# A change to a kernel

A Trainium2 kernel in raw Bass. Each change is traced through the code before it is run; then its result is given, and at the end why.

## The inputs

From the reference program:

~~~python
kernel_name = 'mk_adj_resnorm_d4_adj_r2_af9d91'
~~~

The reference program's inputs, by name, type and shape:

~~~text
x: float32 [64, 128, 128]
adj: float32 [64, 128, 128]
L0_gnn_W_rel: float32 [128, 128]
L0_gnn_b_rel: float32 [128]
L0_gnn_W_root: float32 [128, 128]
L0_gnn_ln_gamma: float32 [128]
L0_gnn_ln_beta: float32 [128]
L1_gnn_w_se: float32 [3, 128]
L1_gnn_b_se: float32 [3]
L1_gnn_conv1_w: float32 [128, 128, 1]
L1_gnn_bn1_g: float32 [128]
L1_gnn_bn1_b: float32 [128]
L1_gnn_bn1_m: float32 [128]
L1_gnn_bn1_v: float32 [128]
L1_gnn_conv2_w: float32 [128, 128, 17]
L1_gnn_bn2_g: float32 [128]
L1_gnn_bn2_b: float32 [128]
L1_gnn_bn2_m: float32 [128]
L1_gnn_bn2_v: float32 [128]
L1_gnn_w_msg: float32 [128, 128]
L1_gnn_b_msg: float32 [128]
L1_gnn_w_ih: float32 [384, 256]
L1_gnn_b_ih: float32 [384]
L1_gnn_w_hh: float32 [384, 128]
L1_gnn_b_hh: float32 [384]
L2_gnn_W0: float32 [256, 128]
L2_gnn_b0: float32 [256]
L2_gnn_W1: float32 [128, 256]
L2_gnn_b1: float32 [128]
L3_gnn_eps: float32 [1]
L3_gnn_W1: float32 [128, 256]
L3_gnn_b1: float32 [256]
L3_gnn_W2: float32 [256, 128]
L3_gnn_b2: float32 [128]
~~~

## The kernel

This version passes the check below. Parts that the changes do not touch are left out, as marked.

~~~python
from contextlib import ExitStack
import numpy as np
import concourse.bass as bass
from concourse import mybir
F32 = mybir.dt.float32
U32 = mybir.dt.uint32
ALU = mybir.AluOpType
ACT = mybir.ActivationFunctionType
X = mybir.AxisListType.X
B, N, D = 64, 128, 128
LEAF = 16
NL = N // LEAF
LQ = NL // 2
LEVELS = (32, 64, 128)
PANELS = ((0, 2), (2, 4)) + tuple((b0, 8) for b0 in range(6, N - 2, 8))
TILES = 4
SWEEPS = 40
GROUPS, STAGES = 4, 10
TURNS = ((0,), (1,), (2, 3))
FG = 16
ROOT_ITERS = 5
SEARCH = ROOT_ITERS - 1
GB = 16
EPS = 2.0 ** -24
ROWS = ("w_keep", "w_new", "e_keep", "e_new", "pole", "weight", "z")
PLANES = (["ident", "iota", "above", "own", f"cut{LEVELS[0]}"] + [f"block{s}" for s in LEVELS]
          + [f"{n}{s}" for s in LEVELS for n in ("diag", "super")] + [f"upper{s}" for s in range(7)])
def planes():
    r, c = np.arange(N)[:, None], np.arange(N)[None, :]
    out = {"ident": r == c, "iota": c + 0 * r, "above": c > r, "own": r // 2 % 4 == c}
    for s in LEVELS:
        out[f"block{s}"] = r // s == c // s
        out[f"diag{s}"], out[f"super{s}"] = c == r % s, c == r % s - 1
        out[f"cut{s}"] = c == (r // s) * s + s // 2 - 1 + (r % s >= s // 2)
    for s in range(7):
        h = 1 << s
        out[f"upper{s}"] = (r // (2 * h) == c // (2 * h)) & (r % (2 * h) < h) & (c % (2 * h) >= h)
    return np.stack([out[n] for n in PLANES], 1).astype(np.float32)
def leaf_consts():
    i = np.arange(LEAF)
    eye = np.eye(LEAF, dtype=np.float32)
    row = np.concatenate([i, i - 100, eye.ravel(), eye[::-1].ravel()]).astype(np.float32)
    return np.broadcast_to(row, (128, row.size)).copy()
class Steps:
    def __init__(self, eng, sem):
        self.eng, self.sem, self.n = eng, sem, 0
    def __call__(self, ins):
        self.n += 1
        ins.then_inc(self.sem, 1)
        self.eng.wait_ge(self.sem, self.n)
        return ins
    def go(self, ins):
        self.n += 1
        ins.then_inc(self.sem, 1)
        return self.n
    def after(self, count):
        self.eng.wait_ge(self.sem, count)
    def rewind(self):
        self.eng.sem_clear(self.sem)
        self.n = 0
def graph_net(nc, args, outs):
    ctx = ExitStack()
    with ctx:
        def sb(name, shape, dt=F32):
            return ctx.enter_context(nc.sbuf_tensor(name, shape, dt))
        def sem(name):
            return ctx.enter_context(nc.semaphore(name))
        def scratch(name, shape):
            return nc.dram_tensor(name, shape, F32, kind="Internal").ap()
# ... lines 70 to 82 left out
        psum = ctx.enter_context(nc.psum_tensor("psum", [128, 8, 512], F32))
        pl = {n: plane[:, i, :] for i, n in enumerate(PLANES)}
        ident = pl["ident"]
        def over(ap, count, axis=1):
            ap = ap.unsqueeze(axis)
            shape = list(ap.shape)
            shape[axis] = count
            return ap.broadcast_to(shape)
        iota_g = pl["iota"][0:B, :]
        HALF = N // 2
        adj_h, adjT_h = (big_b[:, k * HALF * N:(k + 1) * HALF * N].rearrange("p (i j) -> p i j", j=N) for k in range(2))
        PAIRS = 2 * 8
        AW = N + PAIRS
        SLOTS = B if TILES == 1 else 128
        SPAN, OWNED, MW = 128 // TILES, B // TILES, SLOTS // TILES
        a_at = 0
        def carve(*shape):
            nonlocal a_at
            size = int(np.prod(shape))
            flat = big_a[:, a_at:a_at + size]
            a_at += size
            names = " ".join("abcd"[:len(shape)])
            return flat.rearrange(f"p ({names}) -> p {names}", **dict(zip("abcd", shape)))
# ... lines 106 to 108 left out
        PER = 16 // TILES
# ... lines 110 to 113 left out
        VR = 8
# ... lines 115 to 125 left out
        def lane(*shape):
            nonlocal lane_at
            size = int(np.prod(shape))
            flat = big_b[:, lane_at:lane_at + size]
            lane_at += size
            names = " ".join("abcd"[:len(shape)])
            return flat.rearrange(f"p ({names}) -> p {names}", **dict(zip("abcd", shape)))
        RUNS = LQ * LEAF
        l_arr = lane(3, LQ, LEAF)
        l_tri = lane(2, LQ, LEAF)
        l_z = lane(LQ, LEAF, LEAF)
        l_by, l_to = (l_z[:, 2 * n:2 * n + 2].rearrange("p a (b i) c -> p (a b i c)", i=LEAF).rearrange("p (i q e) -> p i q e", i=LEAF, q=LQ)
                      for n in range(2))
        l_t = lane(10, LQ, LEAF)
        l_sq = lane(2 * RUNS + LQ)
        l_root = lane(2 * RUNS + LQ)
        l_cs = lane(2, LQ, LEAF)
        l_s = lane(48, LQ)
        l_out = lane(LEAF, LQ, 8)
        l_n = lane(LQ, LEAF + 1)
        l_two, l_dmask, l_sbit = lane(LQ, LEAF), lane(LQ, LEAF), lane(LQ, LEAF)
        l_keep = sb("l_keep", [128, RUNS])
        vt = sb("vt", [N, B, N])
        left, right = vt[:, 0:16, :], vt[:, 16:32, :]
        v_a, v_b, v_u, v_s = (vt[:, 32 + 8 * n:40 + 8 * n, :].rearrange("p a b -> p (a b)") for n in range(4))
        cols = sb("cols", [N, 8, B])
        g_d = sb("g_d", [B, N])
        g_z = sb("g_z", [B, N])
        g_ds = sb("g_ds", [B, N])
        g_zs = sb("g_zs", [B, N])
        g_on = sb("g_on", [B, N])
        g_rank = sb("g_rank", [B, N])
        g_rows = sb("g_rows", [B, len(ROWS), N])
        g_dall = sb("g_dall", [B, N])
        g_onout = sb("g_onout", [B, N])
        sc_t = sb("sc_t", [128, 8, NL // 2])
        rank_c = sb("rank_c", [N, GB])
# ... lines 163 to 165 left out
        vloop = sem("vector_loop_step")
# ... lines 167 to 175 left out
        def S(name):
            if name not in all_sem:
                all_sem[name] = sem(name)
            return all_sem[name]
        block = ctx.enter_context(nc.Block())
        A = args
# ... lines 182 to 219 left out
        def v_tridiagonal(v, st, lp):
# ... lines 221 to 229 left out
            XR = x_rows[0:SLOTS]
            own = pl["own"][0:SLOTS, 0:4]
            V = v_rows[0:SLOTS]
            P, T = past[0:SLOTS], terms[0:SLOTS]
# ... lines 234 to 379 left out
        def v_leaves(v, st, lp):
# ... lines 381 to 419 left out
            BY_Y, BY_GAM, TO_TINY, TO_SUM, TO_SHIFTED, TO_COUPLED, TO_SEED = 1, 2, 2, 3, 4, 5, 6
            IS_P, IS_R, IS_INVERSE, IS_NUM = 2, 3, 4, 6
# ... lines 422 to 427 left out
            G = kept(l_by, BY_GAM)
            ns, ns_b, ush = l_n[:, :, 1:], l_n[:, :, 0:LEAF], l_n[:, :, 1:]
            t9 = t16(9)
            d16, e16, b16 = l_arr[:, 0], l_arr[:, 1], l_arr[:, 2]
            for tile, x in ((l_by[:, :, :, :], 0.0), (l_to[:, :, :, :], 0.0), (l_out[:, :, :, :], 0.0), (l_n[:, :, :], 0.0), (l_two, 0.0), (l_sbit, 0.0), (run2(0), 0.0), (run2(1), 0.0),
                            (l_keep[:, :], 1.0), (sq[:, 0], 1.0), (sq[:, 1], 0.0), (root_of[:, 0], 1.0), (root_of[:, 1], 0.0),
                            (sq_two, 1.0), (root_two, 1.0), (t16(0), 0.0), (v_s, 0.0), (l_cs[:, 0], 1.0), (l_cs[:, 1], 0.0), (l_t[:, 4:8], 0.0), (ct, 0.0), (same, 0.0)):
                n_set = st.go(v.memset(tile, x))
            st.after(n_set)
            st(v.memset(l_keep[:, 0::LEAF], 0.0))
            for tile, x in ((l_by[:, :, :, 3], 1.0), (l_to[:, :, :, 0], 1.0), (l_to[:, :, :, TO_TINY], 1e-36)):
                n_set = st.go(v.memset(tile, x))
            st.after(n_set)
            rows_of = lambda ap: ap.rearrange("p (q r k) -> p q r k", q=LQ, r=LEAF)
            each_row = lambda k: over(l_cs[:, k, :, ::-1], LEAF, 2)
            v.sem_inc(S("rotated"), 1)
            def rotate(src, dst, expanded):
                lp(v.tensor_tensor(rows_of(v_u), rows_of(src), each_row(0), ALU.mult))
                v.wait_ge(S("rotated"), expanded)
                lp(v.tensor_tensor_scan(dst, v_s, v_u, 0.0, ALU.mult, ALU.add))
                lp.go(v.tensor_tensor(rows_of(v_u), rows_of(src), each_row(1), ALU.mult))
                lp.after(lp.n)
                lp(v.tensor_tensor(rows_of(src)[:, :, :, dn], rows_of(dst)[:, :, :, dn], each_row(0)[:, :, :, up], ALU.mult))
                lp(v.tensor_tensor(rows_of(dst)[:, :, :, dn], rows_of(src)[:, :, :, dn], rows_of(v_u)[:, :, :, up], ALU.add))
            v_front_start(v, st)
            tmp, mask, off = l_cs, l_t[:, 4:6], t16(6)
            def rotation_start(run, at):
                if at == 0:
                    lp.go(v.reciprocal(fa, root_two))
                elif at == 1:
                    lp.go(v.tensor_scalar(tmp, root_of, 1e-30, None, ALU.max))
                elif at == 2:
                    lp.go(v.tensor_scalar(mask[:, 0], run, 0.5, None, ALU.mult))
                elif at == 3:
                    lp.go(v.reciprocal(tmp[:, 0], tmp[:, 0]))
                elif at == 4:
                    lp.go(v.reciprocal(tmp[:, 1], tmp[:, 1]))
                elif at == 5:
                    lp.go(v.tensor_scalar(mask[:, 1], l_sbit, -1.0, 0.5, ALU.mult, ALU.add))
                elif at == 6:
                    lp.go(v.tensor_tensor(fa, fa, sq_two, ALU.mult))
            def rotation_alone(run):
                lp(v.tensor_tensor(mask[:, 1], mask[:, 1], run, ALU.mult))
                lp(v.tensor_tensor(tmp, tmp, sq, ALU.mult))
                lp(v.tensor_tensor(tmp, tmp, root_of, ALU.add))
                lp(v.tensor_tensor(tmp, tmp, mask, ALU.mult))
                lp(v.tensor_tensor(fa, fa, root_two, ALU.add))
                lp(v.reciprocal(fa, fa))
                lp(v.tensor_scalar(ft1, fa, 2.0, None, ALU.mult))
                lp(v.scalar_tensor_tensor(ft0, fa, 2.0, ct, ALU.mult, ALU.mult))
                lp(v.tensor_tensor(c_two, ft0, ft1, ALU.add))
                lp(v.tensor_tensor(s_two, ft0, ft1, ALU.subtract))
                lp(v.tensor_tensor(c_two, c_two, same, ALU.mult))
                lp(v.tensor_tensor(s_two, s_two, same, ALU.mult))
                lp(v.tensor_tensor(c_two, ft0, c_two, ALU.subtract))
                lp(v.tensor_tensor(s_two, s_two, ft1, ALU.add))
                lp(v.tensor_tensor(s_two, s_two, fl2, ALU.mult))
                lp(v.copy_predicated(tmp[:, 0], l_two.bitcast(U32), per(c_two)))
                lp(v.copy_predicated(tmp[:, 1], l_two.bitcast(U32), per(s_two)))
                lp(v.tensor_scalar(off, run, -1.0, 1.0, ALU.mult, ALU.add))
                lp(v.tensor_tensor(tmp[:, 0], tmp[:, 0], off, ALU.add))
                v.sem_inc(S("rotations_ready"), 1)
            def behind_scan(oh, run_before, i):
                if i == 14:
                    lp.go(v.tensor_tensor(rt, t1, roots[:, 0, :], ALU.add))
# ... lines 493 to 521 left out
                elif i == 1:
                    lp.go(v.tensor_tensor(e16, e16, t16(5), ALU.mult))
            def behind_reciprocal(run, run_before, i):
                if i == 14:
                    lp.go(v.reciprocal(ra, roots[:, 1, :]))
# ... lines 527 to 556 left out
                elif i == 1:
                    lp.go(v.copy_predicated(d16[:, :, up], l_two.bitcast(U32)[:, :, dn], per(dhigh)[:, :, dn]))
            def behind_quotients(run, oh, run_before, i):
                if i == 14:
                    lp.go(v.tensor_tensor(mask[:, 1], mask[:, 1], run_before, ALU.mult))
# ... lines 562 to 568 left out
                elif i == 10:
                    lp.go(v.scalar_tensor_tensor(el, ra, 0.5, el_b, ALU.mult, ALU.mult))
                    lp.go(v.tensor_scalar(two, cnt, 1.0, None, ALU.is_equal))
                elif i == 9:
                    lp.go(v.tensor_scalar(nt, two, -1.0, 1.0, ALU.mult, ALU.add))
# ... lines 574 to 576 left out
                    lp.go(v.tensor_tensor(t0, rc, rb, ALU.subtract))
                elif i == 6:
                    lp.go(v.tensor_tensor(t16(7)[:, :, up], l_dmask[:, :, up], l_dmask[:, :, dn], ALU.max))
                elif i == 5:
                    lp.go(v.tensor_scalar(sq_two, cs, 1.0, None, ALU.add))
                elif i == 2:
                    v.sem_inc(S("rotations_ready"), 1)
                elif i == 1:
                    lp.go(v.tensor_tensor(t16(4), oh, per(sig), ALU.mult))
            def sweep(group, u):
                root_done = lambda n: group * (2 * STAGES) + (2 * u + N - 1 + n)
                run, oh = run2(u % 2), t16(8)
                lp.go(v.tensor_scalar(t16(1), e16, 2.0 ** 48, None, ALU.mult))
                lp(v.tensor_tensor(t16(0)[:, :, dn], d16[:, :, dn], d16[:, :, up], ALU.mult))
                lp(v.scalar_tensor_tensor(t16(0), t16(0), -1.0, t16(0), ALU.mult, ALU.max))
                lp(v.tensor_tensor(ns, t16(0), t16(1), ALU.is_lt))
                lp(v.tensor_tensor(t16(2), ns, ns_b, ALU.is_gt))
                lp.go(v.tensor_tensor(e16, e16, ns, ALU.mult))
                lp(v.tensor_tensor_scan(t16(3).rearrange("p q i -> p (q i)"), l_keep[:, :], t16(2).rearrange("p q i -> p (q i)"), 0.0, ALU.mult, ALU.add))
                lp(v.scalar_tensor_tensor(run, t16(3), 1.0, ns, ALU.is_equal, ALU.mult))
                lp(v.tensor_tensor(oh, t16(2), run, ALU.mult))
                lp.go(v.tensor_tensor(l_t[:, 4:7], l_arr[:, :], over(oh, 3, 1), ALU.mult))
                lp.go(v.tensor_tensor(t16(7)[:, :, dn], oh[:, :, dn], d16[:, :, up], ALU.mult))
                lp(v.memset(t16(7)[:, :, L1:LEAF], 0.0))
                lp(v.tensor_reduce(at4, l_t[:, 4:8], X, ALU.add))
                lp.go(v.tensor_tensor(df, dl1, dl, ALU.subtract))
                lp.go(v.tensor_scalar(under[:, 1, :], e2, 1e-30, None, ALU.max))
                lp.go(v.tensor_tensor(kept(l_to, TO_SUM)[:, :, up], e16[:, :, dn], run[:, :, dn], ALU.mult))
                lp(v.scalar_tensor_tensor(kept(l_to, TO_COUPLED)[:, :, up], e16[:, :, dn], -1.0, run[:, :, dn], ALU.mult, ALU.mult))
                lp(v.scalar_tensor_tensor(q_, df, 0.25, df, ALU.mult, ALU.mult))
                v.scalar_tensor_tensor(under[:, 0, :], e2, 1e-30, q_, ALU.max, ALU.add).then_inc(root_wanted, 1)
                lp.go(v.tensor_scalar(t9, d16, 1e-36, None, ALU.mult))
                lp.go(v.scalar_tensor_tensor(adf, df, -1.0, df, ALU.mult, ALU.max))
                lp.go(v.scalar_tensor_tensor(t2, df, 0.0, bl, ALU.is_equal, ALU.mult))
                lp.go(v.tensor_tensor(sm, dl, dl1, ALU.add))
                lp(v.tensor_tensor(dfl, df, fl2, ALU.mult))
                lp.go(v.scalar_tensor_tensor(sg, df, 0.0, t2, ALU.is_ge, ALU.subtract))
                lp.go(v.tensor_scalar(sg1, sm, 0.0, 2.0, ALU.is_ge, ALU.mult))
                lp(v.tensor_scalar(sg2, dfl, 0.0, 2.0, ALU.is_ge, ALU.mult))
                lp.go(v.tensor_scalar(sg, sg, 2.0, -1.0, ALU.mult, ALU.add))
                lp.go(v.tensor_scalar(sg1, sg1, -1.0, None, ALU.add))
                lp.go(v.tensor_scalar(sg2, sg2, -1.0, None, ALU.add))
                lp(v.tensor_scalar(el_b, bl, -2.0, 1.0, ALU.mult, ALU.add))
                lp(v.scalar_tensor_tensor(e2s, e2, -2.0, sg, ALU.mult, ALU.mult))
                v_front_slot(v, lp, group, u, "first")
                rotate((v_a, v_b)[u % 2], (v_b, v_a)[u % 2], group * STAGES + (u + 1))
                v.wait_ge(root_ready, root_done(1))
                run_before = run2(1 - u % 2)
                n_c = lp.go(v.reciprocal(t1, roots[:, 0, :]))
                lp.go(v.tensor_tensor(dr, adf, roots[:, 0, :], ALU.add))
                rotation_start(run_before, 0)
                lp.after(n_c)
                n_c = lp.go(v.tensor_tensor(t1, t1, under[:, 0, :], ALU.mult))
                rotation_start(run_before, 1)
                lp.after(n_c)
                n_c = lp.go(v.tensor_tensor(t2, t1, dr, ALU.add))
                rotation_start(run_before, 2)
                lp.after(n_c)
                n_c = lp.go(v.reciprocal(t2, t2))
                rotation_start(run_before, 3)
                lp.after(n_c)
                n_c = lp.go(v.tensor_tensor(t2, t2, e2s, ALU.mult))
                rotation_start(run_before, 4)
                lp.after(n_c)
# ... lines 641 to 669 left out
                n_u = lp.n
                lp.go(v.tensor_tensor(t16(3), sq[:, 1], kept(l_out, IS_R), ALU.mult))
                lp.after(n_u)
                lp.go(v.copy_predicated(ush, oh.bitcast(U32), t16(4)))
                n_s = lp.go(v.tensor_tensor(l_sbit[:, :, dn], t16(2)[:, :, up], b16[:, :, dn], ALU.not_equal))
                lp.after(n_s)
                lp.go(v.copy_predicated(e16, l_dmask.bitcast(U32), t16(3)))
                lp.go(v.tensor_tensor(t16(5), ush, G, ALU.add))
                n_s = lp.go(v.tensor_tensor(t16(6), t16(2), l_sbit, ALU.not_equal))
                lp.after(n_s)
                lp.go(v.copy_predicated(d16, t16(7).bitcast(U32), t16(5)))
                lp(v.copy_predicated(b16, l_dmask.bitcast(U32), t16(6)))
                v_front_slot(v, lp, group, u, "third")
                lp.rewind()
            with v.Fori(0, GROUPS) as group:
                for u in range(STAGES):
                    sweep(group, u)
            rotate(v_a, v_b, SWEEPS + 1)
            v.wait_ge(root_ready, SWEEPS * 2 + N - 1)
            for at in range(7):
                rotation_start(run2(1), at)
                lp.after(lp.n)
            rotation_alone(run2(1))
            rotate(v_b, v_a, SWEEPS + 2)
            lp(v.tensor_copy(l_z[:, :, ::-1, :], rows_of(v_a).rearrange("p q r k -> p q k r")))
            lp.rewind()
            v.sem_inc(leaves_ready, 1)
        WIDE = GB * N
        GS = tuple(WIDE // s for s in LEVELS)
        NSOLVE = tuple(B // g for g in GS)
        SOLVES = tuple(sum(NSOLVE[:i]) for i in range(len(LEVELS)))
        PAIR = tuple(min(2, n) for n in NSOLVE)
        NPAIR = tuple(n // h for n, h in zip(NSOLVE, PAIR))
        PAIRED = tuple(sum(NPAIR[:i]) for i in range(len(LEVELS)))
        NBATCH = B // GB
        slot = lambda big, i: big[:, i * WIDE:(i + 1) * WIDE]
# ... lines 706 to 717 left out
        def v_level_rows(v, st, lp, lev):
# ... lines 719 to 754 left out
            def side(count):
                nonlocal at_b
                at_b += count
                return big_b[:, at_b - count:at_b]
# ... lines 759 to 802 left out
            R = {n: blocks(g_rows[:, i, :]) for i, n in enumerate(ROWS)}
# ... lines 804 to 947 left out
        NODE_COLS = (("rank", lambda: g_rank[:, :]), ("pole", lambda: g_rows[:, ROWS.index("pole"), :]),
                     ("weight", lambda: g_rows[:, ROWS.index("weight"), :]), ("on", lambda: g_onout[:, :]),
                     ("d", lambda: g_dall[:, :]))
        def v_level_merge(v, st, lp, lev):
# ... lines 952 to 973 left out
            with v.Fori(0, NPAIR[lev]) as i:
                cb = lambda n: col[n][:, bass.ds(i * width, width)]
                loaded = 16 * sum(NSOLVE[x] * (N // LEVELS[x]) for x in range(lev)) + 16 * nb
                def deflation(h):
                    v.wait_ge(S("scan_rows_in"), i * (16 * nb * halves) + (loaded + 16 * nb * h))
                    lp(v.tensor_tensor(mt, new_r, allg(diag_c), ALU.mult))
                    lp(v.tensor_tensor_scan(m_r, row_tiles[:, 0, :], m_t, 0.0, ALU.mult, ALU.add))
                    lp(v.tensor_tensor(mr, mr, ekeep_r, ALU.mult))
                    lp(v.tensor_tensor(mt, enew_r, allg(super_c), ALU.mult))
                    lp(v.tensor_tensor(keep_r, mr, mt, ALU.add))
                    v.sem_inc(S("deflate_ready"), 1)
# ... lines 985 to 1006 left out
                def invert(of=mt):
                    hb, qb = blk // 2, blk // 4
                    lo, hi = of[:, :, 0:hb], of[:, :, hb:]
                    two, rtwo = mr[:, :, 0:hb], mr[:, :, hb:]
                    four_, rlow = mr[:, :, hb + qb:], mr[:, :, hb:hb + qb]
                    lp(v.tensor_tensor(two, lo, hi, ALU.mult))
                    lp(v.tensor_tensor(four_, two[:, :, 0:qb], two[:, :, qb:], ALU.mult))
                    lp(v.reciprocal(four_, four_))
                    lp(v.tensor_tensor(rlow, four_, two[:, :, qb:], ALU.mult))
                    lp(v.tensor_tensor(four_, four_, two[:, :, 0:qb], ALU.mult))
                    lp(v.tensor_tensor(two, rtwo, hi, ALU.mult))
                    lp(v.tensor_tensor(rtwo, rtwo, lo, ALU.mult))
                def products(h):
                    lp(v.tensor_tensor(mt, diff[h], perp(eta, h), ALU.subtract))
                    invert()
                    return v.tensor_tensor(mt, wx[h], mr, ALU.mult)
                def sums(h):
                    lp(products(h))
                    return lp.go(v.tensor_reduce(mine(fe, h), mt, X, ALU.add))
                def quadratic(nth, exact):
# ... lines 1027 to 1030 left out
                    lp(v.scalar_tensor_tensor(t0, t1, 4.0, t0, ALU.mult, ALU.add))
                    v.tensor_scalar(qx, t0, 1e-30, None, ALU.max).then_inc(root_wanted, 1)
                    lp.go(v.tensor_scalar(below, bb, 0.0, None, ALU.is_lt))
                    lp.go(v.tensor_scalar(away, bb, 0.0, None, ALU.is_ge))
# ... lines 1035 to 1087 left out
                for it in range(SEARCH):
# ... lines 1089 to 1091 left out
                    if halves == 2:
                        v.tensor_scalar(mine(eta_neg, 1), mine(eta, 1), -1.0, None, ALU.mult).then_inc(S("guess_ready"), 1)
                        products(0).then_inc(S("product_ready"), 1)
                        v.wait_ge(S("product_ready"), turn(1))
                        v.tensor_tensor(slope, mt, mr, ALU.mult).then_inc(S("product_ready"), 1)
# ... lines 1097 to 1130 left out
                for h in both:
# ... lines 1132 to 1135 left out
                    lp(v.tensor_reduce(mine(t0, h), mr, X, ALU.add))
                v.tensor_scalar(qx, t0, 1e-30, None, ALU.max).then_inc(root_wanted, 1)
                lp(v.tensor_tensor(dy, org, eta, ALU.add))
                lp(v.tensor_tensor(dy, dy, on, ALU.mult))
                lp(v.tensor_tensor(cb("dn"), cb("d"), dy, ALU.add))
# ... lines 1141 to 1193 left out
        FB = 4
# ... lines 1195 to 1197 left out
        WF = FG * N
# ... lines 1199 to 1225 left out
        at = 0
        def wcut(width):
            nonlocal at
            at += width
            return wsb[:, at - width:at]
# ... lines 1231 to 1238 left out
        PB = lambda b, n=N: psum[:, b, :].rearrange("p (g n) -> p g n", g=FB)
# ... lines 1240 to 1258 left out
        def v_front_start(v, st):
            v.wait_ge(S("tri_ps"), 1)
            st(v.tensor_copy(tau_k[:, :], psum[:, 3, 0:B]))
            st(v.tensor_scalar(tau_neg[:, :], tau_k[:, :], -1.0, None, ALU.mult))
            v.wait_ge(S("weights_in"), WEIGHT_DMAS * 16)
            v.wait_ge(S("cleared"), 3)
            st(v.tensor_tensor(b_g[:, 0:256], b_g[:, 0:256], b_hh, ALU.add))
            v.sem_inc(S("front_ready"), 1)
            v.sem_inc(S("x2_stored"), 64)
        def v_scale(v, lp, nth):
            v.wait_ge(S("deviation"), nth)
            lp(v.reciprocal(f_ln[:, 3, :], f_ln[:, 2, :]))
            v.tensor_tensor(f_ln[:, 4, :], f_ln[:, 1, :], f_ln[:, 3, :], ALU.mult).then_inc(S("scale_ready"), 1)
        def v_residual(v, i, b):
            v.wait_ge(S("conv_ps"), i * 4 + (b + 1))
            v.scalar_tensor_tensor(four_flat(f_x1, b), psum[:, 4 + b, :], 0.0, four_flat(f_x, b), ALU.max, ALU.add).then_inc(S("x1_ready"), 1)
        def v_attend(v, i, b):
            v.wait_ge(S("e_ready"), i * 4 + (b + 1))
            v.wait_ge(S("adj_in"), i * 64 + 64)
            v.tensor_tensor(fours(f_e, b), fours(f_e, b), fours(f_adjT, b), ALU.mult).then_inc(S("at_ready"), 1)
        def v_conv_sum(v, i, b):
            v.wait_ge(S("conv2_ps"), i * 4 + (b + 1))
            v.scalar_tensor_tensor(four_flat(f_xc, b), psum[:, 4 + b, :], bn2s, four_flat(f_x1T, b), ALU.mult, ALU.add).then_inc(S("xc_wanted"), 1)
        def v_candidates(v, lp, i, pair):
            n = 0
            for b in pair:
                v.wait_ge(S("rz_ready"), i * 4 + (b + 1))
                k = gate_bank(b)
                n = lp.go(v.tensor_tensor(fours(f_nn, b), fours(f_rz, b)[:, :, 0:N], psum[:, k:k + 4, 3 * N:4 * N], ALU.mult))
            lp.after(n)
            for b in pair:
                k = gate_bank(b)
                v.tensor_tensor(fours(f_nn, b), fours(f_nn, b), psum[:, k:k + 4, 2 * N:3 * N], ALU.add).then_inc(S("n_wanted"), 1)
        def v_keep(v, i, b):
            v.wait_ge(S("rz_ready"), i * 4 + (b + 1))
            z = fours(f_rz, b)[:, :, N:2 * N]
            v.scalar_tensor_tensor(fours(f_x1, b), z, 1.0, fours(f_x1, b), ALU.add, ALU.mult).then_inc(S("mixed"), 1)
        def v_renew(v, i, b):
            v.wait_ge(S("n_ready"), i * 4 + (b + 1))
            z = fours(f_rz, b)[:, :, N:2 * N]
            v.scalar_tensor_tensor(fours(f_nn, b), z, 1.0, fours(f_nn, b), ALU.subtract, ALU.mult).then_inc(S("mixed"), 1)
        def v_updated(v, i, b):
            v.wait_ge(S("mixed"), i * 8 + (4 if b < 2 else 8))
            v.tensor_tensor(fours(f_x1, b), fours(f_x1, b), fours(f_nn, b), ALU.subtract).then_inc(S("x2_sum"), 1)
        def v_front_slot(v, lp, i, u, slot):
            if slot == "first":
                if u in (1, 3):
                    v_scale(v, lp, i * 3 + {1: 1, 3: 2}[u])
                elif u == 2:
                    v.wait_ge(S("x2_stored"), i * 64 + 64)
                    v_residual(v, i, 0)
                    v_residual(v, i, 1)
                elif u == 5:
                    v_attend(v, i, 0)
                    v_attend(v, i, 1)
                elif u == 6:
                    v_conv_sum(v, i, 0)
                    v_conv_sum(v, i, 1)
                elif u == 7:
                    v_candidates(v, lp, i, (0, 1))
                    v_keep(v, i, 0)
                    v_keep(v, i, 1)
                elif u == 8:
                    v_candidates(v, lp, i, (2, 3))
                    v_updated(v, i, 0)
                    v_updated(v, i, 1)
            elif slot == "second":
                if u == 2:
                    v_residual(v, i, 2)
                    v_residual(v, i, 3)
                elif u == 5:
                    v_attend(v, i, 2)
                    v_attend(v, i, 3)
                elif u == 6:
                    v_conv_sum(v, i, 2)
                    v_conv_sum(v, i, 3)
                elif u == 7:
                    v_renew(v, i, 0)
                    v_renew(v, i, 1)
                elif u == 8:
                    v_keep(v, i, 2)
                    v_keep(v, i, 3)
                    v_renew(v, i, 2)
                    v_renew(v, i, 3)
            elif u == 8:
                v_updated(v, i, 2)
                v_updated(v, i, 3)
            elif u == 9:
                v_scale(v, lp, i * 3 + 3)
        def a_fold(a):
            for k in range(2):
                a.wait_ge(S("ln_wanted"), k + 1)
                a.activation(par_t, par_t, ACT.Sqrt).then_inc(S("ln_ready"), 1)
        def a_stats(a, src, scrap, done):
            for g in range(FG):
                ins = a.activation(scrap[:, g, :], src(g), ACT.Copy, accum_out=f_ln[:, 0, g:g + 1])
            ins.then_inc(S("stats"), 1)
            a.wait_ge(S("stats"), done + 1)
            a.mul(f_ln[:, 1, :], f_ln[:, 0, :], -1.0 / D).then_inc(S("stats"), 1)
            a.wait_ge(S("stats"), done + 2)
            for g in range(FG):
                ins = a.activation(scrap[:, g, :], src(g), ACT.Square, bias=f_ln[:, 1, g:g + 1], accum_out=f_ln[:, 2, g:g + 1])
            ins.then_inc(S("stats"), 1)
            a.wait_ge(S("stats"), done + 3)
            a.activation(f_ln[:, 2, :], f_ln[:, 2, :], ACT.Sqrt, bias=eps_ln, scale=1.0 / D).then_inc(S("deviation"), 1)
        def a_normalise(a, dst, src, nth, ready):
            a.wait_ge(S("scale_ready"), nth)
            for b in range(4):
                for g in range(4 * b, 4 * b + 4):
                    ins = a.activation(dst[:, g, :], src(g), ACT.Identity, bias=f_ln[:, 4, g:g + 1], scale=f_ln[:, 3, g:g + 1])
                ins.then_inc(S(ready), 1)
        def a_expand(a, nth):
            a.wait_ge(S("rotations_ready"), nth)
            a.mul(v_s.rearrange("p (q r k) -> p q r k", q=LQ, r=LEAF), over(l_cs[:, 1, :, ::-1], LEAF, 2), -1.0).then_inc(S("rotated"), 1)
        def a_root_table(a, n):
            a.activation(sq_scrap[:, n:n + 1], eps_ln, ACT.Sqrt)
# ... lines 1375 to 1414 left out
        def a_front_late(a, i, u):
# ... lines 1416 to 1439 left out
            elif u == 9:
                a_normalise(a, f_x1, lambda g: f_x1[:, g, :], i * 3 + 3, "x2_ready")
        def transposes(t, bank, src, ready, parts=N):
            for g in range(FB):
                ins = t.transpose(psum[0:parts, bank, g * N:(g + 1) * N], src(g), ident)
            ins.then_inc(ready, 1)
        def pg(bank, g):
            return psum[:, bank, g * N:(g + 1) * N]
# ... lines 1448 to 1516 left out
        ACT_MASKS = 3
        DENSE, DENSE_BEHIND = 12, 4
        def dense(t, bank, count):
            for _ in range(count):
                t.matmul(psum[:, bank, :], ident, plane[:, 0:4, :].rearrange("p a n -> p (a n)"), start=True, stop=True)
# ... lines 1522 to 1582 left out
        def a_mask(a, q, s):
            level, h = q_n1 if s % 2 else q_n0, 1 << s
            a.wait_ge(S("level_zeroed"), (7 - ACT_MASKS) * q + s - ACT_MASKS + 1)
            for at in range(h, N, 2 * h):
                ins = a.activation(level[:, :, at:at + h], q_gram[:, :, at:at + h], ACT.Identity, scale=pl[f"upper{s}"][:, at:at + 1])
            ins.then_inc(S("level_ready"), 1)
# ... lines 1589 to 1650 left out
        def v_tail(v, st, lp):
            def mean(ps, nth, b):
                at = slice(4 * b, 4 * b + 4)
                v.wait_ge(S(ps), nth)
                lp(v.tensor_reduce(f_ln[:, 0, at], PB(4 + b), X, ALU.add))
                v.tensor_scalar(f_ln[:, 1, at], f_ln[:, 0, at], -1.0 / D, None, ALU.mult).then_inc(S("scale_ready"), 1)
            def normalise(dst, ready, nth, b):
                v.wait_ge(S("deviation"), nth)
                lp(v.reciprocal(f_ln[:, 3, 4 * b:4 * b + 4], f_ln[:, 2, 4 * b:4 * b + 4]))
                for g in range(4 * b, 4 * b + 4):
                    ins = v.tensor_scalar(dst[:, g, :], pg(4 + b, g % 4), f_ln[:, 1, g:g + 1], f_ln[:, 3, g:g + 1], ALU.add, ALU.mult)
                ins.then_inc(S(ready), 1)
# ... lines 1663 to 1670 left out
        def a_tail(a):
            each = range(4)
            def deviations(q, n):
                for b in each:
                    nth = 8 * q + 4 * n + b + 1
                    a.wait_ge(S("scale_ready"), 3 * GROUPS + nth)
                    for g in range(4 * b, 4 * b + 4):
                        ins = a.activation(o_scrap[:, g, :], pg(4 + b, g % 4), ACT.Square, bias=f_ln[:, 1, g:g + 1], accum_out=f_ln[:, 2, g:g + 1])
                    ins.then_inc(S("stats"), 1)
                    a.wait_ge(S("stats"), 9 * GROUPS + nth)
                    at = f_ln[:, 2, 4 * b:4 * b + 4]
                    a.activation(at, at, ACT.Sqrt, bias=eps_ln, scale=1.0 / D).then_inc(S("deviation"), 1)
            def moved(dst, b, bank, ps, ready, count):
                a.wait_ge(S(ps), count)
                a.copy(four_flat(dst, b), psum[:, bank, :]).then_inc(S(ready), 1)
            def hidden(b, count, bias0, bias1):
                a.wait_ge(S("hid_ps"), count)
                a.activation(four_flat(o_h0, b), psum[:, 4 + b, :], ACT.Relu, bias=bias0).then_inc(S("hid_ready"), 1)
                a.activation(four_flat(o_h1, b), psum[:, b, :], ACT.Relu, bias=bias1).then_inc(S("hid_ready"), 1)
# ... lines 1690 to 1713 left out
            def layer(b, w0, w1, bias):
                t.matmul(PB(4 + b), ones[:, :], bias, start=True, stop=False)
                for g in of:
                    t.matmul(pg(4 + b, g), o_h0[:, 4 * b + g, :], w0, start=False, stop=False)
                    ins = t.matmul(pg(4 + b, g), o_h1[:, 4 * b + g, :], w1, start=False, stop=g == FB - 1)
                return ins
# ... lines 1720 to 1775 left out
        WEIGHT_DMAS = 19
        def a_tridiagonal(a):
# ... lines 1778 to 1781 left out
            a.wait_ge(S("tri_started"), 1)
            a.wait_ge(S("cleared"), 2)
            for k_panel, (b0, size) in enumerate(PANELS):
                for u in range(size):
# ... lines 1786 to 1796 left out
        def t_tridiagonal(t):
            whole = pl["ident"][0:SLOTS, 0:SLOTS]
            def column(b0, c, ready):
                bank, at = column_place(c)
                for i in range(TILES):
                    first = i * OWNED * AW + b0 + c
                    ins = t.matmul(psum[i * SPAN:(i + 1) * SPAN, bank, at:at + N],
                                   big_a[:, first:first + SPAN * AW // 2:AW // 2], ident, start=True, stop=True)
                    if ready:
                        ins.then_inc(S(ready), 1)
            def raw_turned(k):
                t.wait_ge(S("x_row"), k + 1)
                t.transpose(psum[:, 1, 0:SLOTS], x_rows[0:SLOTS, k % 2, :], whole).then_inc(S("x_node_ps"), 1)
# ... lines 1810 to 1813 left out
            for k_panel, (b0, size) in enumerate(PANELS):
                for u in range(size):
# ... lines 1816 to 1825 left out
                    for q in range(PER):
                        if u == 0 and k_panel:
                            t.wait_ge(S("update_read"), 16 * (k_panel - 1) + max(9, 4 * q + 4))
                        if u == 0 and q == PER - 1:
                            column(b0, 1, "next_column_ps")
# ... lines 1831 to 1883 left out
            def a_search_root(a, i, nth, width):
                a.wait_ge(root_wanted, i * (ROOT_ITERS + 1) + nth)
                a.activation(ms[:, 15, 0:width], ms[:, 26, 0:width], ACT.Sqrt).then_inc(root_ready, 1)
            def root(n, ap):
                a.wait_ge(root_wanted, n)
                a.activation(ap, ap, ACT.Sqrt).then_inc(root_ready, 1)
# ... lines 1890 to 1948 left out
                                def values(h, count):
                                    for g in range(count):
                                        at = h * GS[lev] + g
                                        ins = a.activation(tile_g(row_tiles[:, 3, :], g), tile_g(m_t, g), ACT.Copy, accum_out=ms[:, 9, at:at + 1])
                                    ins.then_inc(S("product_summed"), 1)
# ... lines 1954 to 1983 left out
                def to_graph():
                    t.wait_ge(S("merged"), lev + 1)
                    t.transpose(psum[0:B, 0, 0:N], col["dn"], ident)
                    t.transpose(psum[0:B, 1, 0:N], col["zn"], ident).then_inc(S("to_graph"), 1)
                    t.wait_ge(S("to_graph_read"), lev + 1)
# ... lines 1989 to 2030 left out
                        t.wait_ge(S("vt_new"), i * subs + done)
                    t.sem_inc(S("perm_free"), 1)
                    t.sem_inc(S("sec_free"), 1)
            t_tail(t)
        @block.gpsimd
        def _(p):
            p.memset(big_a[:, 0:B * AW + AW], 0.0).then_inc(S("cleared"), 1)
            p.wait_ge(S("cleared"), 1)
            p.wait_ge(S("lap_ready"), 1)
            p.memset(v_masked[:, :, :], 0.0).then_inc(S("cleared"), 1)
            p.wait_ge(tri_ready, 1)
            p.memset(f_hp, 0.0).then_inc(S("cleared"), 1)
            p.memset(vt[:, 0:32, :], 0.0).then_inc(S("cleared"), 1)
            p.wait_ge(leaves_ready, 1)
            p.memset(vt[:, 32:, :], 0.0).then_inc(S("cleared"), 1)
            p.sem_inc(S("deflate_spread"), 1)
            for lev in range(len(LEVELS)):
                for q in TURNS[lev]:
                    p_turn(p, q)
        @block.sync
        def _(sy):
            sy.dma_start(par[:, 0:15], A["columns"]).then_inc(S("par_in"), 16)
            sy.dma_start(l3_eps, A["L3_gnn_eps"].rearrange("(a b) -> a b", a=1).broadcast_to([D, 1])).then_inc(S("par_in"), 16)
            for h in range(2):
                sy.dma_start(adj_h[h * B:(h + 1) * B], A["adj"][:, h * HALF:(h + 1) * HALF, :]).then_inc(adj_g_in, 16)
            sy.dma_start(plane[:, :, :], A["planes"]).then_inc(consts_in, 16)
            sy.dma_start(leafc[:, :], A["leaf_consts"]).then_inc(consts_in, 16)
            for h in range(2):
# ... lines 2059 to 2077 left out
            strips = [[slice(h * HALF + c * HALF // 2, h * HALF + (c + 1) * HALF // 2) for h in range(2)] for c in range(2)]
            sy.wait_ge(S("cleared"), 1)
            for c in range(2):
                sy.wait_ge(S("lap_ready"), c + 1)
# ... lines 2082 to 2090 left out
            for k_panel, (b0, size) in enumerate(PANELS):
                for u in range(size):
# ... lines 2093 to 2105 left out
                    if 16 <= k < 16 + WEIGHT_DMAS:
                        dst, src = weights[k - 16]
                        sy.dma_start(dst, src).then_inc(S("weights_in"), 16)
            if TILES > 1:
                sy.wait_ge(S("tri_started"), 3)
# ... lines 2111 to 2130 left out
                    sy.dma_start(x2d[:, bass.ds(i * FG + 4 * b, FB), :], fours(f_x1, b)).then_inc(S("x2_stored"), 16)
            sy.wait_ge(S("x2_sum"), GROUPS * 4)
            sy.dma_start(q_early, vecs_dram[:, 0:FG, :]).then_inc(S("v_in"), 16)
            sy.wait_ge(leaves_ready, 1)
            sy.dma_start(leaf_d_dram.rearrange("g (h w) -> (g h) w", h=2), l_arr[:, 0].rearrange("p q i -> p (q i)"))\
                .then_inc(leaves_stored, 16)
            sy.dma_start(leaf_v_dram.rearrange("g (h q) c r -> (g h) (q c r)", h=2),
                         l_z.rearrange("p q c r -> p (q c r)")).then_inc(leaves_stored, 16)
            sy.wait_ge(S("x2_ready"), GROUPS * 4)
            for b in range(4):
                sy.dma_start(x2d[:, B - FG + 4 * b:B - FG + 4 * b + 4, :], fours(f_x1, b)).then_inc(S("x2_stored"), 16)
            sy.wait_ge(leaves_stored, 64)
            sy.wait_ge(S("cleared"), 5)
            for b in range(NL):
                rr = slice(b * LEAF, (b + 1) * LEAF)
                sy.dma_start(vt[rr, :, rr], leaf_v_dram[:, b].rearrange("g c r -> c g r")).then_inc(leaves_in, 16)
            sy.dma_start(col["dn"], leaf_d_dram.rearrange("g n -> n g"), allow_slow_non_contiguous=True).then_inc(leaves_in, 16)
            vd = vecs_dram
            turned = turn_dram.rearrange("g n c -> n g c")
            for lev in range(len(LEVELS)):
                sy.wait_ge(S("merged"), lev + 1)
                if lev == 0:
                    sy.wait_ge(S("x2_stored"), 64 * GROUPS + 64)
                for q in TURNS[lev]:
                    at = slice(FG * q, FG * q + FG)
                    if q:
                        sy.wait_ge(S("turn_ps"), 4 * q)
                        sy.dma_start(q_v, vd[:, at, :]).then_inc(S("v_in"), 16)
                    if q != TURNS[lev][-1]:
                        sy.wait_ge(S("turn_ready"), 4 * q + 4)
                        sy.dma_start(turned[:, at, :], q_out).then_inc(S("turn_stored"), 16)
                sy.wait_ge(S("rows_ready"), lev + 1)
                nb, blk = N // LEVELS[lev], LEVELS[lev]
# ... lines 2164 to 2169 left out
                for i in range(NPAIR[lev]):
                    def rows_from(tiles, kinds, h, came):
                        first = (i * PAIR[lev] + h) * GS[lev]
                        for b in range(nb):
                            rr = slice(b * blk, (b + 1) * blk)
                            src = of_block[b][kinds, first:first + GS[lev], :]
                            sy.dma_start(tiles[rr].rearrange("p r (g n) -> p r g n", n=blk),
                                         src.unsqueeze(0).broadcast_to([blk, src.shape[0], GS[lev], blk])).then_inc(S(came), 16)
                    sy.wait_ge(S("deflate_spread"), i * PAIR[lev] + (SOLVES[lev] + 1))
                    sy.wait_ge(S("solved"), i + (PAIRED[lev] + 1))
                    rows_from(row_tiles[:, 0:4], slice(0, 4), 0, "scan_rows_in")
                    if i == 0:
                        sy.wait_ge(S("turn_ready"), 4 * q + 4)
                        sy.dma_start(turned[:, at, :], q_out).then_inc(S("turn_stored"), 16)
                        sy.wait_ge(S("turn_stored"), 16 * q + 16)
                    rows_from(row_tiles[:, 4:7], slice(4, 7), 0, "pole_rows_in")
# ... lines 2186 to 2192 left out
            def tail_loads(q):
                at = slice(FG * q, FG * q + FG)
                for dst, src in zip(o_in[q % 2], (turned, x2d, ad)):
                    sy.dma_start(dst, src[:, at, :]).then_inc(S("tail_in"), 16)
            tail_loads(0)
            for q in range(GROUPS):
# ... lines 2199 to 2226 left out
def kernel(**inputs):
    from concourse import bacc as _bacc
    from concourse.bass_utils import run_bass_kernel_spmd as _run
    nc = _bacc.Bacc("TRN2", target_bir_lowering=False, num_devices=1)
    arrays = layouts(inputs)
    args = {n: nc.dram_tensor(n, a.shape, mybir.dt.from_np(a.dtype), kind="ExternalInput").ap() for n, a in arrays.items()}
    out = nc.dram_tensor("out", (B, N, D), F32, kind="ExternalOutput").ap()
    graph_net(nc, args, {"out": out})
    return _run(nc, [arrays], core_ids=[0]).results[0]["out"]
~~~

## The check

Each version is built for the chip and then run in the instruction-level simulator with its race detector on. The run must end, and the outputs must be finite and agree with the reference within bounds. A version can fail by a data race, a semaphore race, a deadlock, NaN or inf, wrong values, a read of memory that it has not written, or a refusal by the build. The simulator fills memory that was never written with NaN and refuses most reads of bytes that still belong to an earlier tile. The race detector takes semaphore waits and drains, with what follows from them, as order. Queue order serves between TensorE's matmuls and transposes, except in the row-tile case below; on another engine it does not order a compute instruction's write after an earlier compute instruction's read, whatever the distance. It also counts as data races, when nothing orders them, two engines on one PSUM bank and 32-partition quadrant, reads included; two matmuls from different row tiles of one tiling mode into one bank and quadrant; and two Pool instructions in which different Q7 cores both read or both write the same 16 partitions, the cores being counted from each operand's start partition. A wait on an engine's compute instruction covers its earlier compute instructions. Most reads of SBUF or PSUM bytes last written under another tensor's name are refused, padding included.

## Change 1, to the kernel above

~~~diff
--- before.py
+++ after.py
@@ -147,7 +147,7 @@
         l_keep = sb("l_keep", [128, RUNS])
         vt = sb("vt", [N, B, N])
         left, right = vt[:, 0:16, :], vt[:, 16:32, :]
-        v_a, v_b, v_u, v_s = (vt[:, 32 + 8 * n:40 + 8 * n, :].rearrange("p a b -> p (a b)") for n in range(4))
+        v_a, v_b, v_u, v_s, v_w = (vt[:, at:at + 8, :].rearrange("p a b -> p (a b)") for at in (32, 40, 48, 56, 0))
         cols = sb("cols", [N, 8, B])
         g_d = sb("g_d", [B, N])
         g_z = sb("g_z", [B, N])
@@ -441,14 +441,16 @@
             rows_of = lambda ap: ap.rearrange("p (q r k) -> p q r k", q=LQ, r=LEAF)
             each_row = lambda k: over(l_cs[:, k, :, ::-1], LEAF, 2)
             v.sem_inc(S("rotated"), 1)
+            def products(src, part):
+                q, half = part // 2 % LQ, slice(part % 2 * (LEAF // 2), (part % 2 + 1) * (LEAF // 2))
+                to, by = (v_u, 0) if part < 2 * LQ else (v_w, 1)
+                lp.go(v.tensor_tensor(rows_of(to)[:, q, half], rows_of(src)[:, q, half], each_row(by)[:, q, half], ALU.mult))
             def rotate(src, dst, expanded):
-                lp(v.tensor_tensor(rows_of(v_u), rows_of(src), each_row(0), ALU.mult))
+                lp.after(lp.n)
                 v.wait_ge(S("rotated"), expanded)
                 lp(v.tensor_tensor_scan(dst, v_s, v_u, 0.0, ALU.mult, ALU.add))
-                lp.go(v.tensor_tensor(rows_of(v_u), rows_of(src), each_row(1), ALU.mult))
-                lp.after(lp.n)
                 lp(v.tensor_tensor(rows_of(src)[:, :, :, dn], rows_of(dst)[:, :, :, dn], each_row(0)[:, :, :, up], ALU.mult))
-                lp(v.tensor_tensor(rows_of(dst)[:, :, :, dn], rows_of(src)[:, :, :, dn], rows_of(v_u)[:, :, :, up], ALU.add))
+                lp(v.tensor_tensor(rows_of(dst)[:, :, :, dn], rows_of(src)[:, :, :, dn], rows_of(v_w)[:, :, :, up], ALU.add))
             v_front_start(v, st)
             tmp, mask, off = l_cs, l_t[:, 4:6], t16(6)
             def rotation_start(run, at):
@@ -586,40 +588,71 @@
             def sweep(group, u):
                 root_done = lambda n: group * (2 * STAGES) + (2 * u + N - 1 + n)
                 run, oh = run2(u % 2), t16(8)
+                turned = (v_a, v_b)[u % 2]
                 lp.go(v.tensor_scalar(t16(1), e16, 2.0 ** 48, None, ALU.mult))
-                lp(v.tensor_tensor(t16(0)[:, :, dn], d16[:, :, dn], d16[:, :, up], ALU.mult))
-                lp(v.scalar_tensor_tensor(t16(0), t16(0), -1.0, t16(0), ALU.mult, ALU.max))
-                lp(v.tensor_tensor(ns, t16(0), t16(1), ALU.is_lt))
-                lp(v.tensor_tensor(t16(2), ns, ns_b, ALU.is_gt))
+                n_c = lp.go(v.tensor_tensor(t16(0)[:, :, dn], d16[:, :, dn], d16[:, :, up], ALU.mult))
+                products(turned, 0)
+                lp.after(n_c)
+                n_c = lp.go(v.scalar_tensor_tensor(t16(0), t16(0), -1.0, t16(0), ALU.mult, ALU.max))
+                products(turned, 1)
+                lp.after(n_c)
+                n_c = lp.go(v.tensor_tensor(ns, t16(0), t16(1), ALU.is_lt))
+                products(turned, 2)
+                lp.after(n_c)
+                n_c = lp.go(v.tensor_tensor(t16(2), ns, ns_b, ALU.is_gt))
+                products(turned, 3)
+                lp.after(n_c)
                 lp.go(v.tensor_tensor(e16, e16, ns, ALU.mult))
-                lp(v.tensor_tensor_scan(t16(3).rearrange("p q i -> p (q i)"), l_keep[:, :], t16(2).rearrange("p q i -> p (q i)"), 0.0, ALU.mult, ALU.add))
-                lp(v.scalar_tensor_tensor(run, t16(3), 1.0, ns, ALU.is_equal, ALU.mult))
-                lp(v.tensor_tensor(oh, t16(2), run, ALU.mult))
+                n_c = lp.go(v.tensor_tensor_scan(t16(3).rearrange("p q i -> p (q i)"), l_keep[:, :], t16(2).rearrange("p q i -> p (q i)"), 0.0, ALU.mult, ALU.add))
+                products(turned, 4)
+                lp.after(n_c)
+                n_c = lp.go(v.scalar_tensor_tensor(run, t16(3), 1.0, ns, ALU.is_equal, ALU.mult))
+                products(turned, 5)
+                lp.after(n_c)
+                n_c = lp.go(v.tensor_tensor(oh, t16(2), run, ALU.mult))
+                products(turned, 6)
+                lp.after(n_c)
                 lp.go(v.tensor_tensor(l_t[:, 4:7], l_arr[:, :], over(oh, 3, 1), ALU.mult))
                 lp.go(v.tensor_tensor(t16(7)[:, :, dn], oh[:, :, dn], d16[:, :, up], ALU.mult))
                 lp(v.memset(t16(7)[:, :, L1:LEAF], 0.0))
-                lp(v.tensor_reduce(at4, l_t[:, 4:8], X, ALU.add))
+                n_c = lp.go(v.tensor_reduce(at4, l_t[:, 4:8], X, ALU.add))
+                products(turned, 7)
+                lp.after(n_c)
                 lp.go(v.tensor_tensor(df, dl1, dl, ALU.subtract))
                 lp.go(v.tensor_scalar(under[:, 1, :], e2, 1e-30, None, ALU.max))
                 lp.go(v.tensor_tensor(kept(l_to, TO_SUM)[:, :, up], e16[:, :, dn], run[:, :, dn], ALU.mult))
-                lp(v.scalar_tensor_tensor(kept(l_to, TO_COUPLED)[:, :, up], e16[:, :, dn], -1.0, run[:, :, dn], ALU.mult, ALU.mult))
-                lp(v.scalar_tensor_tensor(q_, df, 0.25, df, ALU.mult, ALU.mult))
+                n_c = lp.go(v.scalar_tensor_tensor(kept(l_to, TO_COUPLED)[:, :, up], e16[:, :, dn], -1.0, run[:, :, dn], ALU.mult, ALU.mult))
+                products(turned, 8)
+                lp.after(n_c)
+                n_c = lp.go(v.scalar_tensor_tensor(q_, df, 0.25, df, ALU.mult, ALU.mult))
+                products(turned, 9)
+                lp.after(n_c)
                 v.scalar_tensor_tensor(under[:, 0, :], e2, 1e-30, q_, ALU.max, ALU.add).then_inc(root_wanted, 1)
                 lp.go(v.tensor_scalar(t9, d16, 1e-36, None, ALU.mult))
                 lp.go(v.scalar_tensor_tensor(adf, df, -1.0, df, ALU.mult, ALU.max))
                 lp.go(v.scalar_tensor_tensor(t2, df, 0.0, bl, ALU.is_equal, ALU.mult))
                 lp.go(v.tensor_tensor(sm, dl, dl1, ALU.add))
-                lp(v.tensor_tensor(dfl, df, fl2, ALU.mult))
+                n_c = lp.go(v.tensor_tensor(dfl, df, fl2, ALU.mult))
+                products(turned, 10)
+                lp.after(n_c)
                 lp.go(v.scalar_tensor_tensor(sg, df, 0.0, t2, ALU.is_ge, ALU.subtract))
                 lp.go(v.tensor_scalar(sg1, sm, 0.0, 2.0, ALU.is_ge, ALU.mult))
-                lp(v.tensor_scalar(sg2, dfl, 0.0, 2.0, ALU.is_ge, ALU.mult))
+                n_c = lp.go(v.tensor_scalar(sg2, dfl, 0.0, 2.0, ALU.is_ge, ALU.mult))
+                products(turned, 11)
+                lp.after(n_c)
                 lp.go(v.tensor_scalar(sg, sg, 2.0, -1.0, ALU.mult, ALU.add))
                 lp.go(v.tensor_scalar(sg1, sg1, -1.0, None, ALU.add))
                 lp.go(v.tensor_scalar(sg2, sg2, -1.0, None, ALU.add))
-                lp(v.tensor_scalar(el_b, bl, -2.0, 1.0, ALU.mult, ALU.add))
-                lp(v.scalar_tensor_tensor(e2s, e2, -2.0, sg, ALU.mult, ALU.mult))
+                n_c = lp.go(v.tensor_scalar(el_b, bl, -2.0, 1.0, ALU.mult, ALU.add))
+                products(turned, 12)
+                lp.after(n_c)
+                n_c = lp.go(v.scalar_tensor_tensor(e2s, e2, -2.0, sg, ALU.mult, ALU.mult))
+                products(turned, 13)
+                lp.after(n_c)
+                products(turned, 14)
+                products(turned, 15)
                 v_front_slot(v, lp, group, u, "first")
-                rotate((v_a, v_b)[u % 2], (v_b, v_a)[u % 2], group * STAGES + (u + 1))
+                rotate(turned, (v_b, v_a)[u % 2], group * STAGES + (u + 1))
                 v.wait_ge(root_ready, root_done(1))
                 run_before = run2(1 - u % 2)
                 n_c = lp.go(v.reciprocal(t1, roots[:, 0, :]))
@@ -684,12 +717,16 @@
             with v.Fori(0, GROUPS) as group:
                 for u in range(STAGES):
                     sweep(group, u)
+            for part in range(4 * LQ):
+                products(v_a, part)
             rotate(v_a, v_b, SWEEPS + 1)
             v.wait_ge(root_ready, SWEEPS * 2 + N - 1)
             for at in range(7):
                 rotation_start(run2(1), at)
                 lp.after(lp.n)
             rotation_alone(run2(1))
+            for part in range(4 * LQ):
+                products(v_b, part)
             rotate(v_b, v_a, SWEEPS + 2)
             lp(v.tensor_copy(l_z[:, :, ::-1, :], rows_of(v_a).rearrange("p q r k -> p q k r")))
             lp.rewind()
~~~

### Trace

1. Hunks in order.
 - Hunk 1: adds `v_w`, the bytes of `vt[:, 0:8, :]`, beside `v_a, v_b, v_u, v_s` at graphs 32 to 63.
 - Hunk 2: adds `products(src, part)`, which writes an eighth of `v_u` (parts 0 to 7) or of `v_w` (parts 8 to 15). `rotate` loses both its multiplies, starts with `lp.after(lp.n)`, and its last add reads `v_w`.
 - Hunk 3: in `sweep`, many `lp(...)` become `n_c = lp.go(...)`, a `products(turned, k)`, then `lp.after(n_c)`. The semaphore is the one behind `lp`.
 - Hunk 4: after the loop, 16 products precede each of the two last rotations.

2. Shapes. `LQ = 4`, `LEAF = 16`, so `rows_of` of 1024 elements is [p, 4, 16, 16]. Part 0 gives q = 0 and rows 0:8 into `v_u`; part 7 gives q = 3 and rows 8:16. Part 8 gives 8 // 2 % 4 = 0, rows 0:8, into `v_w` with `by = 1`; part 15 gives q = 3, rows 8:16. `each_row(by)[:, q, half]` is [p, 8, 16], which matches. All 16 parts are issued in a sweep (0 to 7 by the reduce, 8 to 15 by the end of the sign block), so both buffers are complete. All are SBUF operands of one partition range on VectorE, which is legal.

3. Are the products computed from the right `l_cs`? They now run at the head of the sweep instead of inside `rotate`. The writes of `l_cs` go through `tmp` in `rotation_start` and the later rotation lines, which follow `rotate` in the same sweep. The previous sweep ends with an `lp(...)` on `copy_predicated(b16, ...)` before `lp.rewind()`, and a wait on an engine's compute instruction covers its earlier compute instructions. So sweep u reads the factors finished in sweep u-1, as before. The new `lp.after(lp.n)` in `rotate` closes the reads before the later writes of `l_cs`.

4. Are `src` and `v_u` free? `turned` at u = 0 is `v_a`, at u = 1 is `v_b`; the previous `rotate` wrote it with its last `lp(...)`, which waits. The previous reader of `v_u`, the scan, is also inside `lp(...)`. `rotate` overwrites `src` at `dn` only after `lp.after(lp.n)`, so products have read it. That dependency closes on every trip, and for the tail `products(v_a, ...)` and `products(v_b, ...)` likewise.

5. Do the relaxed chain waits keep the chain safe? Each `lp.after(n_c)` waits on the count of the chain instruction itself; the product after it raises the count by one more. Can the product's increment satisfy the wait early? The Trainium skill's PSUM page says VectorE's queue is strict FIFO, and the check takes a wait on an engine's compute instruction as covering its earlier compute instructions; the count reaches `n_c` with the `n_c`-th increment, and the product is number `n_c + 1`. Unwaited neighbours, such as `e16 * ns`, have smaller counts and are covered. This closes.

6. `v_w` is a new name for old bytes: who else writes `vt[:, 0:8, :]`? GpSimd does: after `p.wait_ge(tri_ready, 1)` come `p.memset(f_hp, 0.0).then_inc(S("cleared"), 1)`, then `p.memset(vt[:, 0:32, :], 0.0).then_inc(S("cleared"), 1)`. The first memset is of `big_a` (1), then `v_masked` (2), `f_hp` (3), `vt[:, 0:32]` (4), `vt[:, 32:]` (5). So the clear of graphs 0 to 31 is announced by the value 4.

7. Does VectorE wait for 4 before part 8 in sweep 0? `v_front_start` runs just before the sweeps and has `v.wait_ge(S("cleared"), 3)`. That covers `f_hp` and the two before it, not the later memset of `vt[:, 0:32]`. Other waits printed on the way are those in `st`, `tri_ps`, `weights_in`, and in the sweep `lp`, `root_ready`, `rotated` and the front semaphores; none is incremented by the Pool after that memset. The only printed wait above 3 is `sy.wait_ge(S("cleared"), 5)` on the sync queue, behind `leaves_ready`, which VectorE raises only after the last rotation. Lines of `v_leaves` before and inside the sweep are left out and are not guessed at; of the printed lines none supplies the order.

8. Is the order available in reverse, memset after products? The Pool's memset waits only on `tri_ready`, raised before the leaves work; it does not wait for the rotations. So `vt[:, 0:8]` is written by GpSimd and by `products(turned, 8)` with nothing between them. The SBUF page of the Trainium skill concerns port contention, which is not ordering. The conflict is a write against a write, and the add's read of `v_w` is unordered with the memset too.

9. A second effect: should those bytes be zero afterwards? The leaf DMAs write `vt[rr, :, rr]`, only the 16-wide diagonal blocks. The second clear, `p.memset(vt[:, 32:, :], 0.0)` after `leaves_ready`, restores graphs 32 to 63 where `v_a` to `v_s` lived. Nothing printed clears graphs 0 to 7 again after the last `products(v_b, part)`. Off-diagonal blocks of `vt` for eight graphs would hold rotation products, so the eigenvectors of those graphs would be wrong even if the memset finished early.

10. Remaining places. `left` and `right` share these bytes, but their uses are in lines left out, and the zeroing after `tri_ready` suggests that they end there. `l_z` and `leaf_v_dram` do not share these bytes. No semaphore count other than `lp` changes, so no deadlock appears.

11. Weighing: the unordered Pool memset against the VectorE products in `v_w` holds on every schedule by the printed waits and is met in the first sweep. The stale off-diagonal values come much later, at the merges. The forecast is a data race on `vt[:, 0:8, :]`, with wrong values behind it.

Verdict before the run: it fails with a data race (chance of passing: 3 in 100).

### Result

The version failed with a data race.

~~~text
RaceCondition: Single-core race (core 0)
WRITE(vt) without proper synchronization with prior op WRITE(vt) which is Pool instruction #8, but this WRITE is only synchronized with Pool instructions through #7.
Prior Instruction I-33241 :  PL Memset out=[dt.float32@vt_set:[[8192, 128], [1, 4096]]] mode=Const constant=0  update:S[cleared]++1
Current Instruction I-11354 : DVE TensorTensor out=[dt.float32@vt_set:[[8192, 128], [1, 128]]] in=[dt.float32@vt_set+4096:[[8192, 128], [1, 128]], dt.float32@big_b_set+2327:[[16384, 128], [0, 8], [-1, 16]]] op=AluOpType.mult  update:S[vector_loop_step]++1
~~~

## Trying a fix

Steps 6 to 9 found it: DVE I-11354 writes `v_w` beside Pool #8, I-33241, the fourth `cleared` memset; the wait for 3 reaches only #7. The repair must order both writes and restore zeros in graphs 0 to 7 before the leaf DMAs.

~~~diff
--- before.py
+++ after.py
@@ -1299,5 +1299,5 @@
             st(v.tensor_scalar(tau_neg[:, :], tau_k[:, :], -1.0, None, ALU.mult))
             v.wait_ge(S("weights_in"), WEIGHT_DMAS * 16)
-            v.wait_ge(S("cleared"), 3)
+            v.wait_ge(S("cleared"), 4)
             st(v.tensor_tensor(b_g[:, 0:256], b_g[:, 0:256], b_hh, ALU.add))
             v.sem_inc(S("front_ready"), 1)
@@ -2080,4 +2080,5 @@
             p.memset(vt[:, 0:32, :], 0.0).then_inc(S("cleared"), 1)
             p.wait_ge(leaves_ready, 1)
+            p.memset(vt[:, 0:8, :], 0.0)
             p.memset(vt[:, 32:, :], 0.0).then_inc(S("cleared"), 1)
             p.sem_inc(S("deflate_spread"), 1)
~~~

The fourth clear needs only `tri_ready`, so the new wait ends and orders it before every product. The added memset follows `leaves_ready`, after the last read of `v_w`, and the sync wait for 5 covers it through the next Pool memset, so no count moves. A left-out use of vt[:, 0:8] during the leaves, or a step that relied on its early zeros, is the remaining risk; it seems small. Chance of passing: 86 in 100.

The patched version passed the check.

The run confirms the order of clear and products. The second clear of graphs 0 to 7 had no run of its own, and the patched version was not run on a chip. It cures the fault and keeps the change, but VectorE now waits in `v_front_start` for the whole early clear, an overlap given up. Narrowing that clear to `vt[:, 8:32, :]` is another possible repair of the order; whether a left-out line needs the early zeros in graphs 0 to 7 cannot be seen. "needs only `tri_ready`" is false: `lap_ready` and `cleared` at 1 come earlier in the Pool queue.

## Why change 1 failed

The rule is the check's: two engines' writes to the same bytes need an order between them, which the race detector takes from semaphore waits and drains, with what follows from them. The Trainium skill's architecture page agrees: engines run in parallel, and unsynchronised access to the same memory is a real hazard. Before the change, no printed line of the sweep names graphs 0 to 7; the places of the `f_` buffers are in lines left out. In the failing version, a clear that lands on a chip between the products and the add that reads `v_w` would zero products and so give wrong values (not run).

The trace in hindsight. Step 1 says that `rotate` loses both its multiplies, but it loses two of three: the one that writes `rows_of(src)[:, :, :, dn]` stays. Step 10 says that `left` and `right` share the bytes of graphs 0 to 7, but only `left` does, since `right` is `vt[:, 16:32, :]`. Step 8 says that the Pool's memset waits only on `tri_ready`, but the waits for `lap_ready` and for `cleared` at 1 stand before it in the same queue; none of the three waits for the rotations. None of these touches the finding. Steps 6 and 7 decided it, and they hold.

Step 8's "raised before the leaves work" for `tri_ready`, and step 10's reading of where the uses of `left` and `right` end, rest on left-out lines; the finding needs neither.

Step 9's second fault, rotation products left in graphs 0 to 7, is sound on the printed lines, but the failing run stopped before it. The patched version does not have it: it clears those graphs again after `leaves_ready`, ahead of the Pool memset whose increment the sync queue awaits before the leaf DMAs.

To carry over. When a change gives an engine scratch space inside an existing buffer, list every other engine's reads and writes of those bytes, clears included. For each, find the wait or drain, direct or through other engines, that puts it before or after the new use; where a semaphore value gives that order, compare it with the value awaited. Check too that the bytes are restored where later readers rely on their old contents.
